# A change to a kernel

A Trainium2 kernel in raw Bass. Each change is traced through the code before it is run; then its result is given, and at the end why.

## The inputs

From the reference program:

~~~python
kernel_name = 'mk_adj_resnorm_d1_adj_r2_649efa'
_drawn_inputs = setup_inputs
def setup_inputs(seed: int=0):
    np.random.seed(seed)
    _w = jnp.asarray
    def _rec_inputs():
        import jax
        import jax.numpy as jnp
        _gk = jax.random.key(seed)
        x = -0.000929 + 1 * jax.random.normal(jax.random.fold_in(_gk, 1), (8192, 128), jnp.float32)
        _w = (1.0 + jnp.arange(8192, dtype=jnp.float32)) ** (-0.5)
        _w = _w / _w.mean()
        _pij = jnp.clip(0.00195312 * _w[:, None] * _w[None, :], 0.0, 1.0)
        _a = jax.random.uniform(jax.random.fold_in(_gk, 2), (8192, 8192)) < _pij
        _af = _a.astype(jnp.float32)
        adj = _af
        return (x, adj)
    x, adj = _rec_inputs()
    def _L0_gnn_setup():
        import jax, jax.numpy as jnp
        import numpy as np
        N, IN_DIM, OUT_DIM, HEADS = (2048, 128, 128, 4)
        D_K = OUT_DIM // HEADS
        NEG_SLOPE = 0.2
        key = jax.random.key(seed)
        k1, k2, k3, k4, k5 = jax.random.split(key, 5)
        H = jax.random.normal(k1, (N, IN_DIM), dtype=jnp.float32)
        A = jax.random.randint(k2, (N, N), 0, 2).astype(jnp.float32)
        W = jax.random.normal(k3, (OUT_DIM, IN_DIM), dtype=jnp.float32) * (1.0 / np.sqrt(IN_DIM))
        a_l = jax.random.normal(k4, (HEADS, D_K), dtype=jnp.float32) * 0.1
        a_r = jax.random.normal(k5, (HEADS, D_K), dtype=jnp.float32) * 0.1
        return {'H': H, 'A': A, 'W': W, 'a_l': a_l, 'a_r': a_r}
    _L0_gnn_all = _L0_gnn_setup()
    _L0_gnn_in = {k: v for k, v in _L0_gnn_all.items() if k in ('W', 'a_l', 'a_r')}
    del _L0_gnn_all
    return {'x': x, 'adj': adj, 'L0_gnn_W': _L0_gnn_in['W'], 'L0_gnn_a_l': _L0_gnn_in['a_l'], 'L0_gnn_a_r': _L0_gnn_in['a_r']}
def setup_inputs(seed=0):
    import zlib
    import numpy as np
    out = dict(_drawn_inputs(seed))
    spreads = {}
    factors = {}
    for name, (base, spread) in spreads.items():
        noise = np.random.default_rng([zlib.crc32(name.encode()), seed]).standard_normal(out[name].shape)
        drawn = base * np.exp(spread * noise) if base else spread * noise
        out[name] = jnp.asarray(drawn.astype(out[name].dtype))
    for name, factor in factors.items():
        out[name] = (out[name] * factor).astype(out[name].dtype)
    return out
~~~

## The kernel

This version passes the check below. Parts that the changes do not touch are left out, as marked.

~~~python
import numpy as np
import concourse.bass as bass
from concourse import mybir
from contextlib import ExitStack
def gat_kernel(nc, x, adj, W, a_l, a_r, out):
    fp32, bf16, fp8, i32 = mybir.dt.float32, mybir.dt.bfloat16, mybir.dt.float8e4, mybir.dt.int32
    ALU, ACT, AX = mybir.AluOpType, mybir.ActivationFunctionType, mybir.AxisListType
    P = 128
    N, D = x.shape
    H, DK = a_l.shape
    SLOPE, EPS = 0.2, 1e-5
    NT = N // P
    SUB = 8
    CI = SUB * P
    NC = N // CI
    NP = 2
    HP = H // NP
    STEPS = NT // 2
    Q = NC * NP * STEPS
    E = DK + 1
    S3 = 3 * E
    ITEMS = 2 * HP * SUB
    PB = 512 // S3
# ... lines 24 to 37 stand in the diff
    BIG = 2.0 ** 100
    BYTES = (0x30, 0x38, 0x38, 0x08)
# ... lines 40 to 56 stand in the diff
    ON_VECTOR = [0]
    for q in range(Q):
        ON_VECTOR.append(ON_VECTOR[q] + (on_scalar(q) < 4))
    COMPARES = [(i, h) for i in range(2) for h in range(HP)]
    ctx = ExitStack()
    with ctx:
        def sb(name, shape, dt):
            return ctx.enter_context(nc.sbuf_tensor(name, shape, dt))
        def sem(name):
            return ctx.enter_context(nc.semaphore(name))
        l_dram = nc.dram_tensor("l_scratch", [NC, H * SUB, P], fp32, kind="Internal").ap()
        v_dram = nc.dram_tensor("v_scratch", [NP, P, NT, VW], bf16, kind="Internal").ap()
        acache = sb("acache", [P, RING, CI], fp8)
        abuf = sb("abuf", [P, 2, SUB, JB * P], fp32)
        lrow = sb("lrow", [P, NP, HP, CI], fp32)
        bmask = sb("bmask", [P, 4, HP, 2, CI], fp8)
        cmask = sb("cmask", [P, 2, HP, 2, CI], fp8)
        vring = sb("vring", [P, 4, 2, VW], bf16)
        rtab = sb("rtab", [P, NT, 2 * H], fp32)
        uu = sb("uu", [P, NC, 2, H, SUB], fp32)
        identf = sb("identf", [P, P], fp32)
        pack = sb("pack", [P, P // 4], bf16)
        diag = sb("diag", [P, P // 4], i32)
        w_nat = sb("w_nat", [P, P], fp32)
        w_t = sb("w_t", [P, WH], fp32)
        acol = sb("acol", [P, 2], fp32)
        ablk = sb("ablk", [P, 2 * H], fp32)
        vt = sb("vt", [P, VS, G, 2 * HP, S3], bf16)
        acc = sb("acc", [P, ITEMS, E], fp32)
        dn = sb("dn", [P, ITEMS], fp32)
        den = sb("den", [P, ITEMS // 2], fp32)
        rden = sb("rden", [P, ITEMS // 2], fp32)
        wgt = sb("wgt", [P, ITEMS], fp32)
        st = sb("st", [P, SUB, 6], fp32)
        mv = sb("mv", [P, SUB, 2], fp32)
        epsc = sb("epsc", [P, 2 * SUB], fp32)
        vrs = sb("vrs", [P, SUB], fp32)
        nmr = sb("nmr", [P, SUB], fp32)
# ... lines 95 to 120 stand in the diff
        um = crow[:, 2 * NT * H:4 * NT * H].rearrange("p (b c h j) -> p b c h j", b=2, h=H, j=SUB)
        lcols = crow[:, 4 * NT * H:5 * NT * H]
        l_t = crow[:, 5 * NT * H:6 * NT * H].rearrange("p (a n) -> p a n", n=P)
        psum = ctx.enter_context(nc.psum_tensor("psum", [P, BANKS, 512], fp32))
# ... lines 125 to 137 stand in the diff
        v_in = [sem(f"v_in{k}") for k in range(4)]
        lrow_in, cmp_act, cmp_dve = [sem("lrow_in0"), sem("lrow_in1")], sem("cmp_act"), sem("cmp_dve")
        b_ready, c_ready, half_done, mm_done, bank_free = (sem(s) for s in ("b_ready", "c_ready", "half_done", "mm_done", "bank_free"))
        dn_step, pm_done, ov_done, mn_done, em_done = (sem(s) for s in ("dn_step", "pm_done", "ov_done", "mn_done", "em_done"))
        xr_in, z_done, o_done, st_done, mv_ready = (sem(s) for s in ("xr_in", "z_done", "o_done", "st_done", "mv_ready"))
        var_done, vrs_done, nmr_done, y_ready, y_stored = (sem(s) for s in ("var_done", "vrs_done", "nmr_done", "y_ready", "y_stored"))
        block = ctx.enter_context(nc.Block())
        def wait(eng, s, value):
            if not (isinstance(value, int) and value <= 0):
                eng.wait_ge(s, value)
        @block.sync
        def _(sp):
            def load_block(n):
                c, jb = n // BLOCKS, n % BLOCKS
                wait(sp, tr_done, JB // 2 * (n - 1))
                for half in range(2):
                    rows = adj[c * CI + half * CI // 2:c * CI + (half + 1) * CI // 2, jb * JB * P:(jb + 1) * JB * P]
                    sp.dma_start(abuf[:, n % 2, half * SUB // 2:(half + 1) * SUB // 2],
                                 rows.rearrange("(j p) m -> p j m", p=P)).then_inc(a_loaded[n % 2], 16)
            def load_lrow(c, p):
# ... lines 158 to 171 stand in the diff
                sp.wait_ge(v_lo, n + 1)
                sp.dma_start(v_dram[p, :, G * g:G * g + G], vt[:, n % VS].rearrange("q t i e -> q t (i e)")).then_inc(v_out[n % VS], 16)
            def as_bytes(rows, c, s):
                return rows[c * CI:(c + 1) * CI, :].rearrange("(j s w) d -> s w j d", s=4, w=P // 4)[s]
            def load_xr(c):
                wait(sp, z_done, c)
                if c == 0:
                    sp.wait_ge(v_lo, NP * NG)
                for s in range(4):
                    sp.dma_start(xr[s::4], as_bytes(x, c, s)).then_inc(xr_in, 16)
            def store_y(c):
                sp.wait_ge(y_ready, SUB * (c + 1))
                for s in range(4):
                    sp.dma_start(as_bytes(out, c, s), yout[s::4]).then_inc(y_stored, 16)
            sp.dma_start(w_nat[:, :], W[:, :]).then_inc(w_in, 16)
# ... lines 187 to 211 stand in the diff
                    loaded += 1
                turned += len(TURNED[q])
                if s == 3 and p == 1 and c < NC - 1:
# ... lines 215 to 226 stand in the diff
        @block.tensor
# ... lines 228 to 262 stand in the diff
                    pe.wait_ge(a_loaded[buf], 32 * (r // 4 + 1))
                wait(pe, evac_done, r)
                for i in range(2):
                    at = (2 * r + i) % JB
                    for j in range(SUB):
                        block_hi = abuf[:, buf, j, at * P:(at + 1) * P].bitcast(bf16)[:, 1::2]
                        last = nc.tensor.matmul(trp[:, i, j * P // 4:(j + 1) * P // 4], block_hi, pack[:, :], start=True, stop=True)
                last.then_inc(tr_done, 1)
            def step(q):
                c, p, s = WHERE[q]
                w = c * NP + p
                def product(mask, item, i, h, b, j):
                    bank, at = item // PB, item % PB
                    opening = s == 0 and i == 0 and at == 0
                    if opening:
# ... lines 278 to 285 stand in the diff
                        for j in range(SUB):
                            last = product(bmask[:, q % 4, h], h * SUB + j, i, h, 0, j)
                last.then_inc(half_done, 1)
                for r in TURNED[q]:
                    turn_pair(r)
                pe.wait_ge(c_ready, q + 1)
                for i in range(2):
                    for h in range(HP):
# ... lines 294 to 319 stand in the diff
                nc.scalar.copy(acache[:, at:at + 2].rearrange("p t n -> p (t n)").bitcast(i32),
                               trp.rearrange("p i n -> p (i n)")).then_inc(evac_done, 1)
            def part(n, e, src, done):
                dst = vt[:, n % VS].rearrange("p t i e -> p (t i) e")
                nc.scalar.copy(dst[:, :, e:e + E], src).then_inc(done, 1)
            def highest(n):
# ... lines 326 to 346 stand in the diff
                    last = nc.scalar.activation(bmask[:, q % 4, h, i], lrow[:, p, h], ACT.Relu,
                                                bias=rtab[:, t, H + hh:H + hh + 1], scale=BIG, saturate=False)
                last.then_inc(cmp_act, 1)
            def elu_exp(w):
                c, p = w // NP, w % NP
                mine = slice(p * HP * DK, (p + 1) * HP * DK)
                act.wait_ge(mn_done, w + 1)
                wait(act, y_stored, 4 * 16 * c)
# ... lines 355 to 358 left out
                    nc.scalar.activation(yout[:, j], zz[:, j], ACT.Identity, bias=nmr[:, j:j + 1],
                                         scale=vrs[:, j:j + 1]).then_inc(y_ready, 1)
            act.wait_ge(um_done, 1)
            for b in range(2):
# ... lines 363 to 368 stand in the diff
                    compare(q + 2)
# ... lines 370 to 380 stand in the diff
            elu_exp(NC * NP - 1)
            normalise(NC - 1, range(SUB))
        @block.vector
        def _(dve):
            dve.wait_ge(consts_zero, 1)
            dve.wait_ge(a_in, 32)
# ... lines 387 to 414 stand in the diff
            r_top = rmax.rearrange("p (o h) -> p o h", o=1).to_broadcast([P, NT, H])
# ... lines 416 to 465 stand in the diff
                at = (c * NT + 2 * s) % RING
                pair = words(acache[:, at:at + 2].rearrange("p t n -> p (t n)"))
                return pair.rearrange("p (o n) -> p o n", o=1).to_broadcast([P, HP, 2 * CI // 4])
            def mask_words(mask):
                return words(mask.rearrange("p h i n -> p h (i n)"))
            def add_diagonal(c, half):
                n = c * NT + SUB * c + 4 * half
                dve.wait_ge(evac_done, n // 2 + 2)
                row = words(acache.rearrange("p t n -> p (t n)"))
                at = (n % RING * CI + 4 * half * P) // 4
                loops = bass.AP(row.tensor, row.offset + at, [row.ap[0], [(CI + P) // 4, 4], [1, P // 4]])
                nc.vector.tensor_tensor(loops, loops, diag.rearrange("p (o n) -> p o n", o=1).to_broadcast([P, 4, P // 4]),
# ... lines 478 to 485 stand in the diff
                for i, h in COMPARES[on_scalar(q):]:
                    t, hh = 2 * s + i, p * HP + h
                    last = nc.vector.tensor_scalar(bmask[:, q % 4, h, i], lrow[:, p, h], rtab[:, t, hh:hh + 1], None,
                                                   ALU.is_ge, saturate=False)
                last.then_inc(cmp_dve, 1)
            def mask_b(q):
                c, p, s = WHERE[q]
                dve.wait_ge(evac_done, STEPS * c + s + 1)
                dve.wait_ge(cmp_act, q + 1)
                wait(dve, cmp_dve, ON_VECTOR[q + 1])
                if s >= 4 * c or p > 0:
                    dve.wait_ge(diag_done, 2 * c + (2 if p > 0 or s >= 4 * c + 2 else 1))
                m = mask_words(bmask[:, q % 4])
                nc.vector.tensor_tensor(m, m, adj_words(c, s), ALU.bitwise_and).then_inc(b_ready, 1)
            def mask_c(q):
                c, p, s = WHERE[q]
                dve.wait_ge(b_ready, q + 1)
                wait(dve, mm_done, q - 1)
                nc.vector.tensor_tensor(mask_words(cmask[:, q % 2]), adj_words(c, s), mask_words(bmask[:, q % 4]),
                                        ALU.bitwise_xor).then_inc(c_ready, 1)
            def add_parts(banks):
                for b in banks:
                    n = min(PB, ITEMS - b * PB)
                    nc.vector.tensor_reduce(acc[:, b * PB:b * PB + n],
                                            psum[:, b, 0:n * S3].rearrange("p (i s e) -> p i e s", s=3, e=E),
                                            AX.X, ALU.add).then_inc(bank_free, 1)
            def take_first_sums(w):
                dve.wait_ge(half_done, STEPS * (w + 1))
                add_parts(range(FIRST_BANKS))
            def take_last_sums(w):
                dve.wait_ge(mm_done, STEPS * (w + 1))
                add_parts(range(FIRST_BANKS, BANKS))
            def weights(w, part):
# ... lines 519 to 522 left out
                if part == 0:
                    dve.wait_ge(bank_free, BANKS * (w + 1))
                    if w == 0:
                        dve.wait_ge(uu_done, 2)
                    nc.vector.tensor_tensor(halves(dn[:, :]), acc[:, :, DK].rearrange("p (b i) -> p b i", b=2), u_c, ALU.mult).then_inc(dn_step, 1)
                if part == 1:
                    dve.wait_ge(dn_step, 4 * w + 1)
                    nc.vector.tensor_tensor(den[:, :], dn[:, 0:ITEMS // 2], dn[:, ITEMS // 2:ITEMS], ALU.add).then_inc(dn_step, 1)
# ... lines 531 to 553 left out
            def residual(c):
                dve.wait_ge(ov_done, NP * (c + 1))
                dve.wait_ge(xr_in, 4 * 16 * (c + 1))
                wait(dve, y_ready, SUB * c)
                nc.vector.scalar_tensor_tensor(zz[:, :], ov[:, :], 0.0, xr[:, :], ALU.max, ALU.add).then_inc(z_done, 1)
            def add_exp(c):
                dve.wait_ge(em_done, NP * (c + 1))
                dve.wait_ge(z_done, c + 1)
                nc.vector.scalar_tensor_tensor(zz[:, :], em[:, :], -1.0, zz[:, :], ALU.add, ALU.add).then_inc(o_done, 1)
            def statistics(c):
                dve.wait_ge(o_done, c + 1)
                for j in range(SUB):
                    last = nc.vector.bn_stats(st[:, j], zz[:, j])
                last.then_inc(st_done, 1)
            def moments(c):
                dve.wait_ge(st_done, c + 1)
                for j in range(SUB):
                    last = nc.vector.bn_aggr(mv[:, j], st[:, j])
                last.then_inc(mv_ready, 1)
# ... lines 573 to 581 stand in the diff
                mask_b(q)
                if s == 1 and w > 0:
# ... lines 584 to 614 stand in the diff
                        residual(c - 1)
                    if s == 6:
                        add_exp(c - 1)
                    if s == 7:
# ... lines 619 to 623 left out
            w = NC * NP - 1
            take_first_sums(w)
            take_last_sums(w)
            for part in range(4):
                weights(w, part)
# ... lines 629 to 631 left out
            residual(NC - 1)
            add_exp(NC - 1)
            statistics(NC - 1)
            moments(NC - 1)
            mean_part(NC - 1)
        @block.gpsimd
# ... lines 638 to 651 stand in the diff
                pool.wait_ge(var_done, c + 1)
                wait(pool, y_ready, SUB * c)
                nc.gpsimd.tensor_tensor(vrs[:, :], vrs[:, :], epsc[:, SUB:2 * SUB], ALU.pow).then_inc(vrs_done, 1)
_INS = ['x', 'adj', 'L0_gnn_W', 'L0_gnn_a_l', 'L0_gnn_a_r']
_OUTS = [((8192, 128), 'float32')]
def kernel(**inputs):
# ... lines 658 to 663 left out
    for name in _INS:
        a = _np.ascontiguousarray(inputs[name])
        arrays[f"in_{name}_dram"] = a
        args.append(nc.dram_tensor(f"in_{name}_dram", a.shape, _mybir.dt.from_np(a.dtype), kind="ExternalInput").ap())
    for i, (shape, dtype) in enumerate(_OUTS):
        dt = _mybir.dt.from_np(_np.dtype(dtype))
        args.append(nc.dram_tensor(f"out_{i}_dram", shape, dt, kind="ExternalOutput").ap())
# ... lines 671 to 674 left out
~~~

## The check

Each version is built for the chip and then run in the instruction-level simulator with its race detector on. The run must end, and the outputs must be finite and agree with the reference within bounds. A version can fail by a data race, a semaphore race, a deadlock, NaN or inf, wrong values, a read of memory that it has not written, or a refusal by the build. The simulator fills memory that was never written with NaN and refuses most reads of bytes that still belong to an earlier tile. The race detector takes semaphore waits and drains, with what follows from them, as order. Queue order serves between TensorE's matmuls and transposes, except in the row-tile case below; on another engine it does not order a compute instruction's write after an earlier compute instruction's read, whatever the distance. It also counts as data races, when nothing orders them, two engines on one PSUM bank and 32-partition quadrant, reads included; two matmuls from different row tiles of one tiling mode into one bank and quadrant; and two Pool instructions in which different Q7 cores both read or both write the same 16 partitions, the cores being counted from each operand's start partition. A wait on an engine's compute instruction covers its earlier compute instructions. Most reads of SBUF or PSUM bytes last written under another tensor's name are refused, padding included.

## Change 1, to the kernel above

~~~diff
--- before.py
+++ after.py
@@ -24,14 +24,16 @@
     BANKS = -(-ITEMS // PB)
     FIRST_BANKS = HP * SUB // PB
     VW = HP * 2 * S3
-    WH = H * E + 2 * H
+    WH = H * DK + 2 * H
+    WB = NT * HP * E
     JB = 4
     BLOCKS = NT // JB
     XG = NT // 4
     G = 8
     NG = NT // G
     EVERY_STEPS = STEPS // NG
-    AHEAD = 8
+    AHEAD = 4
+    XS = 8
     LEAD = 18
     RING = NT + 4
     VS = 3
@@ -40,17 +42,18 @@
     def step_no(c, p, s):
         return (c * NP + p) * STEPS + s
     def pairs_at(q):
-        if q < 24:
+        if q < STEPS + 2 - AHEAD:
             return [AHEAD + q]
-        if q % 2 or 26 < q < STEPS:
+        if q % 2 or q < STEPS:
             return []
-        r = (NT + q - 24) // 2 if q < STEPS else q // 2 + LEAD
-        return [r] if r < NC * STEPS else []
+        return [q // 2 + LEAD] if q // 2 + LEAD < NC * STEPS else []
     WHERE = [(c, p, s) for c in range(NC) for p in range(NP) for s in range(STEPS)]
     TURNED = [pairs_at(q) for q in range(Q)]
     assert [n for t in TURNED for n in t] == list(range(AHEAD, NC * STEPS))
     def on_scalar(q):
         c, p, s = WHERE[q]
+        if q < STEPS:
+            return 2 if s % 5 == 4 else 3
         if s in ((1, 3, 6, 8), (1, 3))[p]:
             return 4
         return 2 if s >= (9, 7)[p] and (s - (9, 7)[p]) % 4 == 0 else 3
@@ -95,26 +98,23 @@
         vv = sb("vv", [P, NT, H, 2], fp32)
         rmax1 = sb("rmax1", [P, H], fp32)
         rmax = sb("rmax", [P, H], fp32)
-        LATE = max(ITEMS * DK + 5 * SUB * D, (4 * G + NT) * HP * E)
+        VF = G * 2 * HP * E
+        LATE = max(ITEMS * DK + 5 * SUB * D, 2 * VF + WB)
         late = sb("late", [P, LATE], fp32)
         pm = late[:, 0:ITEMS * DK].rearrange("p (i d) -> p i d", d=DK)
         ov, mn, em, zz, xr = (late[:, ITEMS * DK + i * SUB * D:ITEMS * DK + (i + 1) * SUB * D].rearrange("p (j d) -> p j d", d=D)
                               for i in range(5))
         yout = em
-        VF = G * 2 * HP * E
-        WB = NT * HP * E
         whole = acache.rearrange("p t n -> p (t n)").bitcast(fp32)
-        wh = whole[:, (RING * CI) // 4 - NT * WH:].rearrange("p (t w) -> p t w", w=WH)
-        first = whole[:, (RING * CI) // 4 - NT * WH - 4 * VF:]
-        vf = [first[:, i * VF:(i + 1) * VF].rearrange("p (i e) -> p i e", e=E) for i in (0, 1)]
-        vr = [first[:, i * VF:(i + 1) * VF].rearrange("p (i e) -> p i e", e=E) for i in (2, 3)]
-        vf.append(late[:, 0:VF].rearrange("p (i e) -> p i e", e=E))
-        vr.append(late[:, VF:2 * VF].rearrange("p (i e) -> p i e", e=E))
-        wh_b = late[:, 2 * VF:2 * VF + WB].rearrange("p (t w) -> p t w", w=HP * E)
-        assert 2 * AHEAD * CI <= RING * CI - 4 * NT * WH - 16 * VF
+        x_t = whole[:, 4 * CI:4 * CI + N].rearrange("p (t n) -> p t n", n=P)
+        wh = [whole[:, RING * CI // 4 - WB:].rearrange("p (t w) -> p t w", w=HP * E),
+              late[:, 2 * VF:2 * VF + WB].rearrange("p (t w) -> p t w", w=HP * E)]
+        lrow_flat, acc_flat = lrow[:, 1].rearrange("p h n -> p (h n)"), acc.rearrange("p i e -> p (i e)")
+        vf = [lrow_flat[:, 0:VF].rearrange("p (i e) -> p i e", e=E), late[:, 0:VF].rearrange("p (i e) -> p i e", e=E)]
+        vr = [acc_flat.rearrange("p (i e) -> p i e", e=E), late[:, VF:2 * VF].rearrange("p (i e) -> p i e", e=E)]
+        assert VF == ITEMS * E and 4 * CI + N <= RING * CI // 4 - WB
         brow = bmask.rearrange("p s h i n -> p (s h i n)").bitcast(fp32)
-        xs = brow[:, 0:4 * 4 * P].rearrange("p (s j d) -> p s j d", s=4, d=P)
-        x_t = brow[:, 16 * P:24 * P].rearrange("p (s n) -> p s n", s=2)
+        xs = brow.rearrange("p (s j d) -> p s j d", s=XS, d=P)
         crow = cmask.rearrange("p s h i n -> p (s h i n)").bitcast(fp32)
         dr = crow[:, 0:NT * H].rearrange("p (t h) -> p t h", h=H)
         tl = crow[:, NT * H:2 * NT * H].rearrange("p (c h j) -> p c h j", h=H, j=SUB)
@@ -125,13 +125,14 @@
         trp = ctx.enter_context(nc.psum_tensor("trp", [P, 2, CI // 4], fp32))
         consts_zero, consts, w_in, a_in = sem("consts_zero"), sem("consts"), sem("w_in"), sem("a_in")
         w_tr, ablk_done, wa_done, wt_done = (sem(s) for s in ("w_tr", "ablk_done", "wa_done", "wt_done"))
-        x_in = [sem(f"x_in{s}") for s in range(4)]
-        x_tr, x_copied, wh_done, wh_copied = sem("x_tr"), sem("x_copied"), sem("wh_done"), sem("wh_copied")
+        x_in = [sem(f"x_in{s}") for s in range(XS)]
+        x_tr, wh_done, wh_copied = sem("x_tr"), sem("wh_done"), sem("wh_copied")
+        x_copied, lr_done, l_wide, l_wide_in = [sem("x_copied0"), sem("x_copied1")], sem("lr_done"), sem("l_wide"), sem("l_wide_in")
         rmax1_done, rmax_done, tab_step, um_done = sem("rmax1_done"), sem("rmax_done"), sem("tab_step"), sem("um_done")
         vv_done, uu_done, tl_done = sem("vv_done"), sem("uu_done"), sem("tl_done")
         l_tr, l_copied, l_stored, l_back = sem("l_tr"), sem("l_copied"), sem("l_stored"), sem("l_back")
         v_prod, v_hi, v_rest, v_mid, v_lo = (sem(s) for s in ("v_prod", "v_hi", "v_rest", "v_mid", "v_lo"))
-        wh_ones, wh_moved = sem("wh_ones"), sem("wh_moved")
+        wh_ones = sem("wh_ones")
         v_out = [sem(f"v_out{k}") for k in range(VS)]
         a_loaded = [sem("a_loaded0"), sem("a_loaded1")]
         tr_done, evac_done, pack_made, diag_done = sem("tr_done"), sem("evac_done"), sem("pack_made"), sem("diag_done")
@@ -158,14 +159,18 @@
                 if c > 0:
                     sp.wait_ge(cmp_act, step_no(c - 1, p, STEPS - 1) + 1)
                     sp.wait_ge(cmp_dve, ON_VECTOR[step_no(c - 1, p, STEPS - 1) + 1])
+                else:
+                    sp.wait_ge(l_stored, 16)
+                    sp.wait_ge(v_hi, NG)
+                    sp.wait_ge(v_rest, NG)
                 src = l_dram[c:c + 1, p * HP * SUB:(p + 1) * HP * SUB].rearrange("o i n -> o (i n)").to_broadcast([P, HP * CI])
                 sp.dma_start(lrow[:, p].rearrange("q h n -> q (h n)"), src).then_inc(lrow_in[p], 16)
             def load_v(q):
                 c, p, s = WHERE[q]
-                wait(sp, mm_done, q - 3)
-                if c == 0 and s % EVERY_STEPS == 0:
-                    n = p * NG + s // EVERY_STEPS
-                    sp.wait_ge(v_out[n % VS], 16 * (n // VS + 1))
+                sp.wait_ge(mm_done, q - 3)
+                if q == NP * STEPS:
+                    for n in range(NP * NG - VS, NP * NG):
+                        sp.wait_ge(v_out[n % VS], 16 * (n // VS + 1))
                 sp.dma_start(vring[:, q % 4], v_dram[p, :, 2 * s:2 * s + 2]).then_inc(v_in[q % 4], 16)
             def store_v(n):
                 p, g = n // NG, n % NG
@@ -187,25 +192,16 @@
             sp.dma_start(acol[:, 0:1], a_l.rearrange("h (k o) -> (h k) o", o=1)).then_inc(a_in, 16)
             sp.dma_start(acol[:, 1:2], a_r.rearrange("h (k o) -> (h k) o", o=1)).then_inc(a_in, 16)
             for g in range(XG):
-                wait(sp, x_tr, g - 3)
-                sp.dma_start(xs[:, g % 4], x[g * 4 * P:(g + 1) * 4 * P, :].rearrange("(j p) d -> p j d", p=P)).then_inc(x_in[g % 4], 16)
+                wait(sp, x_tr, g - XS + 1)
+                sp.dma_start(xs[:, g % XS], x[g * 4 * P:(g + 1) * 4 * P, :].rearrange("(j p) d -> p j d", p=P)).then_inc(x_in[g % XS], 16)
             load_block(0)
             load_block(1)
             sp.wait_ge(l_copied, 1)
             sp.dma_start(l_dram.rearrange("(a c) i p -> (c i) a p", a=2), l_t[:, :]).then_inc(l_stored, 16)
-            sp.wait_ge(l_stored, 16)
-            load_lrow(0, 0)
-            load_lrow(0, 1)
-            for g in range(NG):
-                if g in (1, 3, 5, 7):
-                    load_block({1: 2, 3: 3, 5: 4, 7: 5}[g])
-                store_v(g)
-            for q in range(3):
-                load_v(q)
-            loaded, turned = 6, AHEAD
+            loaded, turned = 2, AHEAD
             for q in range(Q):
                 c, p, s = WHERE[q]
-                if q + 3 < Q:
+                if NP * STEPS <= q + 3 < Q:
                     load_v(q + 3)
                 while loaded < NC * BLOCKS and JB // 2 * (loaded - 1) <= turned:
                     load_block(loaded)
@@ -215,12 +211,15 @@
                     load_lrow(c + 1, 0)
                 if s == 3 and p == 0 and c > 0:
                     load_lrow(c, 1)
-                if q < STEPS + 1 and s % EVERY_STEPS == 0 and q > 0:
-                    store_v(NG + q // EVERY_STEPS - 1)
-                if s == 16 and p == (0 if c else 1):
-                    if c > 0:
-                        store_y(c - 1)
+                if s == 26 and q < STEPS:
+                    load_lrow(0, 1)
+                if c == 0 and s % EVERY_STEPS == 1:
+                    store_v(q // EVERY_STEPS)
+                if c > 0 and p == 0 and s == 16:
+                    store_y(c - 1)
                     load_xr(c)
+                if s == 30 and q > STEPS and c == 0:
+                    load_xr(0)
             assert loaded == NC * BLOCKS
             store_y(NC - 1)
             sp.wait_ge(y_stored, 4 * 16 * NC)
@@ -228,35 +227,41 @@
         def _(pe):
             pe.wait_ge(consts, 1)
             pe.wait_ge(w_in, 16)
-            nc.tensor.transpose(psum[:, BANKS - 1, 0:P], w_nat[:, :], identf[:, :]).then_inc(w_tr, 1)
+            nc.tensor.transpose(psum[:, 6, 0:P], w_nat[:, :], identf[:, :]).then_inc(w_tr, 1)
             pe.wait_ge(ablk_done, 1)
-            nc.tensor.matmul(psum[:, BANKS - 2, 0:2 * H], w_nat[:, :], ablk[:, :], start=True, stop=True).then_inc(wa_done, 1)
+            nc.tensor.matmul(psum[:, 5, 0:2 * H], w_nat[:, :], ablk[:, :], start=True, stop=True).then_inc(wa_done, 1)
             pe.wait_ge(wt_done, 2)
+            def scores(g):
+                pe.wait_ge(x_copied[g % 2], g // 2 + 1)
+                for tile in range(4 * g, 4 * g + 4):
+                    last = nc.tensor.matmul(psum[:, 6, 2 * H * tile:2 * H * tile + 2 * H], x_t[:, tile], w_t[:, H * DK:WH],
+                                            start=(tile == 0), stop=True, skip_group_check=True)
+                if g == XG - 1:
+                    last.then_inc(lr_done, 1)
+            def wide_rows():
+                for h in range(HP):
+                    column = w_t[:, H * DK + h:H * DK + h + 1].to_broadcast([P, P])
+                    for half in range(2):
+                        rows = x_t[:, 4 * half:4 * half + 4].rearrange("d t (s w) -> d t w s", s=4)
+                        nc.tensor.matmul(psum[:, 2 + 2 * h + half, :], column, rows, start=True, stop=True).then_inc(l_wide, 1)
             def project(g):
-                pe.wait_ge(x_copied, g + 1)
-                wait(pe, wh_copied, 2 * (g - 1))
+                wait(pe, wh_copied, 4 * (g - 1))
                 for j in range(4):
-                    last = nc.tensor.matmul(psum[:, 2 + 2 * (g % 2) + j // 2, (j % 2) * WH:(j % 2 + 1) * WH],
-                                            x_t[:, g % 2, j * P:(j + 1) * P], w_t[:, :], start=(j % 2 == 0), stop=True,
-                                            skip_group_check=True)
+                    last = nc.tensor.matmul(psum[:, 2 + 2 * (g % 2) + j // 2, (j % 2) * H * DK:(j % 2 + 1) * H * DK],
+                                            x_t[:, 4 * g + j], w_t[:, 0:H * DK], start=(j % 2 == 0), stop=True, skip_group_check=True)
                 last.then_inc(wh_done, 1)
             for g in range(XG):
-                pe.wait_ge(x_in[g % 4], 16 * (g // 4 + 1))
-                wait(pe, x_copied, g - 1)
+                pe.wait_ge(x_in[g % XS], 16 * (g // XS + 1))
+                wait(pe, x_copied[g % 2], g // 2)
                 for j in range(4):
-                    last = nc.tensor.transpose(psum[:, g % 2, j * P:(j + 1) * P], xs[:, g % 4, j], identf[:, :])
+                    last = nc.tensor.transpose(psum[:, g % 2, j * P:(j + 1) * P], xs[:, g % XS, j], identf[:, :])
                 last.then_inc(x_tr, 1)
                 if g > 0:
-                    project(g - 1)
-            project(XG - 1)
-            pe.wait_ge(tab_step, 1)
-            for a in range(2):
-                last = nc.tensor.transpose(psum[:, BANKS - 1, a * P:(a + 1) * P], lcols[:, a * P:(a + 1) * P], identf[:, :])
-            last.then_inc(l_tr, 1)
-            pe.wait_ge(l_copied, 1)
-            for a in range(2):
-                last = nc.tensor.transpose(psum[:, BANKS - 2, a * P:(a + 1) * P], l_t[:, a], identf[:, :])
-            last.then_inc(l_back, 1)
+                    scores(g - 1)
+                if g == 3:
+                    wide_rows()
+            scores(XG - 1)
+            pe.wait_ge(l_wide_in, 4)
             def turn_pair(r):
                 buf = r // 2 % 2
                 if r % 2 == 0:
@@ -278,8 +283,16 @@
                         wait(pe, bank_free, BANKS * (w - 1) + bank + 1)
                     col = (h * 2 + b) * S3
                     return nc.tensor.matmul(psum[:, bank, at * S3:(at + 1) * S3], mask[:, i, j * P:(j + 1) * P],
-                                            vring[:, q % 4, i, col:col + S3], start=opening, stop=True, skip_group_check=True)
-                pe.wait_ge(v_in[q % 4], 16 * (q // 4 + 1))
+                                            values(i, col), start=opening, stop=True, skip_group_check=True)
+                def values(i, col):
+                    if c == 0:
+                        n = q // EVERY_STEPS
+                        return vt[:, n % VS, 2 * (q % EVERY_STEPS) + i].rearrange("p k w -> p (k w)")[:, col:col + S3]
+                    return vring[:, q % 4, i, col:col + S3]
+                if c == 0:
+                    pe.wait_ge(v_lo, q // EVERY_STEPS + 1)
+                else:
+                    pe.wait_ge(v_in[q % 4], 16 * ((q - NP * STEPS) // 4 + 1))
                 pe.wait_ge(b_ready, q + 1)
                 for i in range(2):
                     for h in range(HP):
@@ -294,26 +307,61 @@
                         for j in range(SUB):
                             last = product(cmask[:, q % 2, h], (HP + h) * SUB + j, i, h, 1, j)
                 last.then_inc(mm_done, 1)
+            def turn_l():
+                pe.wait_ge(tab_step, 1)
+                for a in range(2):
+                    last = nc.tensor.transpose(psum[:, 0, a * P:(a + 1) * P], lcols[:, a * P:(a + 1) * P], identf[:, :])
+                last.then_inc(l_tr, 1)
+            def turn_l_back():
+                pe.wait_ge(l_copied, 1)
+                for a in range(2):
+                    last = nc.tensor.transpose(psum[:, 1, a * P:(a + 1) * P], l_t[:, a], identf[:, :])
+                last.then_inc(l_back, 1)
             pe.wait_ge(pack_made, 1)
-            for r in range(AHEAD):
+            for g in range(XG):
+                project(g)
+                if g == 1:
+                    turn_l()
+                if g == 4:
+                    turn_l_back()
+                if g in (6, 9):
+                    turn_pair(g // 3 - 2)
+            for r in range(2, AHEAD):
                 turn_pair(r)
-            pe.wait_ge(wh_copied, 2 * XG)
+            pe.wait_ge(wh_copied, 4 * XG)
             pe.wait_ge(tl_done, 1)
             for q in range(Q):
                 step(q)
         @block.scalar
         def _(act):
-            for g in range(XG):
+            for g in range(1, XG, 2):
+                act.wait_ge(x_tr, g + 1)
+                nc.scalar.copy(x_t[:, 4 * g:4 * g + 4].rearrange("p t n -> p (t n)"), psum[:, g % 2, :]).then_inc(x_copied[1], 1)
+                if g in (5, 7):
+                    for half in range(2):
+                        k = g - 5 + half
+                        act.wait_ge(l_wide, k + 1)
+                        nc.scalar.copy(lrow[:, 0, k // 2, half * CI // 2:(half + 1) * CI // 2], psum[:, 2 + k, :]).then_inc(l_wide_in, 1)
+            act.wait_ge(wh_ones, 2)
+            def copy_wh(g):
                 act.wait_ge(wh_done, g + 1)
                 for b in range(2):
-                    nc.scalar.copy(wh[:, 4 * g + 2 * b:4 * g + 2 * b + 2, :],
-                                   psum[:, 2 + 2 * (g % 2) + b, 0:2 * WH].rearrange("p (t w) -> p t w", w=WH)).then_inc(wh_copied, 1)
+                    both = psum[:, 2 + 2 * (g % 2) + b, 0:2 * H * DK].rearrange("p (t h d) -> p t h d", t=2, h=H)
+                    at = 4 * g + 2 * b
+                    for p in range(NP):
+                        nc.scalar.copy(wh[p][:, at:at + 2].rearrange("p t (h e) -> p t h e", e=E)[:, :, :, 0:DK],
+                                       both[:, :, p * HP:(p + 1) * HP]).then_inc(wh_copied, 1)
+            copy_wh(0)
+            copy_wh(1)
             act.wait_ge(tab_step, 3)
             for b, scale in enumerate((1.0, SLOPE)):
                 nc.scalar.activation(vv[:, :, :, b], dr[:, :, :], ACT.Exp, scale=scale).then_inc(vv_done, 1)
             def evacuate(r):
                 act.wait_ge(tr_done, r + 1)
-                if 2 * r >= RING:
+                if 2 * r < RING:
+                    last_group = ((r + 1) * 2 * CI // 4 - 1 - (RING * CI // 4 - WB)) // (G * HP * E)
+                    wait(act, v_prod, last_group + 1)
+                else:
                     before = r - RING // 2
                     act.wait_ge(c_ready, step_no(before // STEPS, 1, before % STEPS) + 1)
                 at = 2 * r % RING
@@ -326,21 +374,30 @@
                 act.wait_ge(v_prod, n + 1)
                 if n >= VS:
                     act.wait_ge(v_out[n % VS], 16 * (n // VS))
-                part(n, 0, vf[n % 2 if n < NG else 2], v_hi)
+                    act.wait_ge(mm_done, EVERY_STEPS * (n - VS + 1))
+                part(n, 0, vf[n // NG], v_hi)
             def middle(n):
                 act.wait_ge(v_rest, n + 1)
-                part(n, E, vr[n % 2 if n < NG else 2], v_mid)
-            for g in range(NG + 1):
-                if g < NG:
-                    highest(g)
-                if g > 0:
-                    middle(g - 1)
-                    if g - 1 < AHEAD:
-                        evacuate(g - 1)
+                part(n, E, vr[n // NG], v_mid)
+            copy_wh(2)
+            highest(0)
+            copy_wh(3)
+            copy_wh(4)
+            middle(0)
+            copy_wh(5)
+            copy_wh(6)
+            evacuate(0)
+            copy_wh(7)
+            copy_wh(8)
+            highest(1)
+            copy_wh(9)
+            evacuate(1)
+            for g in range(10, XG):
+                copy_wh(g)
             def compare(q):
                 c, p, s = WHERE[q]
-                if s == 0:
-                    act.wait_ge(lrow_in[p], 16 * (c + 1))
+                if s == 0 and (p > 0 or c > 0):
+                    act.wait_ge(lrow_in[p], 16 * (c + p))
                 wait(act, mm_done, q - 3)
                 for i, h in COMPARES[:on_scalar(q)]:
                     t, hh = 2 * s + i, p * HP + h
@@ -363,6 +420,8 @@
                 nc.scalar.activation(uu[:, :, b], um[:, b], ACT.Exp).then_inc(uu_done, 1)
             compare(0)
             compare(1)
+            for r in range(2, AHEAD):
+                evacuate(r)
             for q in range(Q):
                 c, p, s = WHERE[q]
                 if q + 2 < Q:
@@ -370,11 +429,11 @@
                 if q > 0:
                     for n in TURNED[q - 1]:
                         evacuate(n)
-                if q < STEPS and s % EVERY_STEPS == 1:
-                    highest(NG + s // EVERY_STEPS)
-                if q < STEPS and s % EVERY_STEPS == 3:
-                    middle(NG + s // EVERY_STEPS)
-                if s == 5 and q > STEPS:
+                if q % EVERY_STEPS == 1 and q // EVERY_STEPS + 1 < NP * NG:
+                    middle(q // EVERY_STEPS + 1)
+                if q % EVERY_STEPS == 3 and q // EVERY_STEPS + 2 < NP * NG:
+                    highest(q // EVERY_STEPS + 2)
+                if q > STEPS and s == (30 if c == 0 else 5):
                     elu_exp(c * NP + p - 1)
                 if c > 0 and p == 0 and s in (12, 13, 14, 15):
                     normalise(c - 1, (2 * s - 24, 2 * s - 23))
@@ -387,28 +446,26 @@
             for h in range(H):
                 last = nc.vector.tensor_copy(ablk[h * DK:(h + 1) * DK, h:h + H + 1:H], acol[h * DK:(h + 1) * DK, :])
             last.then_inc(ablk_done, 1)
-            dve.wait_ge(consts_zero, 3)
+            dve.wait_ge(consts_zero, 2)
             dve.wait_ge(w_tr, 1)
-            nc.vector.tensor_copy(w_t[:, 0:H * E].rearrange("p (h e) -> p h e", e=E)[:, :, 0:DK],
-                                  psum[:, BANKS - 1, 0:P].rearrange("p (h d) -> p h d", d=DK)).then_inc(wt_done, 1)
+            nc.vector.tensor_copy(w_t[:, 0:H * DK], psum[:, 6, 0:P]).then_inc(wt_done, 1)
             dve.wait_ge(wa_done, 1)
-            nc.vector.tensor_copy(w_t[:, H * E:WH], psum[:, BANKS - 2, 0:2 * H]).then_inc(wt_done, 1)
+            nc.vector.tensor_copy(w_t[:, H * DK:WH], psum[:, 5, 0:2 * H]).then_inc(wt_done, 1)
             dve.wait_ge(consts, 1)
             for s, byte in enumerate(BYTES):
                 rows = slice(32 * s, 32 * s + 32)
                 nc.vector.tensor_scalar(pack[rows, :], identf[rows, rows], float(byte << 8 * s), None, ALU.mult)
                 last = nc.vector.tensor_scalar(diag[rows, :], identf[rows, rows], float(byte << 8 * s), None, ALU.mult)
             last.then_inc(pack_made, 1)
-            for g in range(XG):
+            for g in range(0, XG, 2):
                 dve.wait_ge(x_tr, g + 1)
-                wait(dve, wh_done, g - 1)
-                nc.vector.tensor_copy(x_t[:, g % 2], psum[:, g % 2, :]).then_inc(x_copied, 1)
-            dve.wait_ge(wh_copied, 2 * XG)
-            l_all, r_all = wh[:, :, H * E:H * E + H], wh[:, :, H * E + H:WH]
+                nc.vector.tensor_copy(x_t[:, 4 * g:4 * g + 4].rearrange("p t n -> p (t n)"), psum[:, g % 2, :]).then_inc(x_copied[0], 1)
+            dve.wait_ge(lr_done, 1)
+            lr = psum[:, 6, :].rearrange("p (t w) -> p t w", w=2 * H)
+            l_all, r_all = lr[:, :, 0:H], lr[:, :, H:2 * H]
+            nc.vector.tensor_reduce(rmax1[:, :], r_all.rearrange("p t h -> p h t"), AX.X, ALU.max).then_inc(rmax1_done, 1)
             nc.vector.tensor_copy(lcols.rearrange("p (c h j) -> p c h j", h=H, j=SUB),
                                   l_all.rearrange("p (c j) h -> p c h j", j=SUB)).then_inc(tab_step, 1)
-            nc.vector.tensor_reduce(rmax1[:, :], r_all.rearrange("p t h -> p h t"), AX.X, ALU.max).then_inc(rmax1_done, 1)
-            nc.vector.memset(wh[:, :, 0:H * E].rearrange("p t (h e) -> p t h e", e=E)[:, :, :, DK], 1.0).then_inc(wh_ones, 1)
             nc.vector.tensor_scalar(rtab[:, :, 0:H], r_all, -1.0, None, ALU.mult)
             nc.vector.tensor_scalar(rtab[:, :, H:2 * H], r_all, BIG, None, ALU.mult).then_inc(tab_step, 1)
             dve.wait_ge(rmax_done, 1)
@@ -416,50 +473,45 @@
             nc.vector.tensor_tensor(dr[:, :, :], r_all, r_top, ALU.subtract).then_inc(tab_step, 1)
             dve.wait_ge(l_tr, 1)
             nc.vector.tensor_copy(l_t.rearrange("p a (w s) -> p a s w", s=4),
-                                  psum[:, BANKS - 1, 0:2 * P].rearrange("p (a s w) -> p a s w", a=2, s=4)).then_inc(l_copied, 1)
+                                  psum[:, 0, 0:2 * P].rearrange("p (a s w) -> p a s w", a=2, s=4)).then_inc(l_copied, 1)
             nc.vector.memset(epsc[:, 0:SUB], EPS)
             nc.vector.memset(epsc[:, SUB:2 * SUB], -0.5)
             dve.wait_ge(vv_done, 2)
             def weigh(n):
                 p, g = n // NG, n % NG
-                to = vf[n % 2 if n < NG else 2]
-                wait(dve, v_rest, n - (1 if n < NG else 0))
-                wait(dve, v_hi, n - (1 if n < NG else 0))
-                if n == NG:
-                    dve.wait_ge(wh_moved, 1)
-                w4 = (wh_b if p else wh)[:, G * g:G * g + G, 0:HP * E].rearrange("p t (h e) -> p t h e", e=E)
-                v5 = to.rearrange("p (t h b) e -> p t h b e", h=HP, b=2)
+                if g > 0:
+                    dve.wait_ge(v_rest, n)
+                    dve.wait_ge(v_hi, n)
+                if p == 0:
+                    dve.wait_ge(wh_copied, 8 * (g + 1))
+                w4 = wh[p][:, G * g:G * g + G].rearrange("p t (h e) -> p t h e", e=E)
+                v5 = vf[p].rearrange("p (t h b) e -> p t h b e", h=HP, b=2)
                 for b in range(2):
                     vb = vv[:, G * g:G * g + G, p * HP:(p + 1) * HP, b].rearrange("p t (h o) -> p t h o", o=1).to_broadcast([P, G, HP, E])
                     last = nc.vector.tensor_tensor(v5[:, :, :, b], w4, vb, ALU.mult)
                 last.then_inc(v_prod, 1)
             def rest(n):
-                k = n % 2 if n < NG else 2
                 dst = vt[:, n % VS].rearrange("p t i e -> p (t i) e")
                 dve.wait_ge(v_hi, n + 1)
-                wait(dve, v_mid, n - (1 if n < NG else 0))
-                wait(dve, v_lo, n - (1 if n < NG else 0))
-                nc.vector.tensor_tensor(vr[k], vf[k], dst[:, :, 0:E], ALU.subtract).then_inc(v_rest, 1)
+                if n % NG > 0:
+                    dve.wait_ge(v_mid, n)
+                    dve.wait_ge(v_lo, n)
+                nc.vector.tensor_tensor(vr[n // NG], vf[n // NG], dst[:, :, 0:E], ALU.subtract).then_inc(v_rest, 1)
             def lowest(n):
-                k = n % 2 if n < NG else 2
                 dst = vt[:, n % VS].rearrange("p t i e -> p (t i) e")
                 dve.wait_ge(v_mid, n + 1)
-                nc.vector.tensor_tensor(dst[:, :, 2 * E:S3], vr[k], dst[:, :, E:2 * E], ALU.subtract).then_inc(v_lo, 1)
+                nc.vector.tensor_tensor(dst[:, :, 2 * E:S3], vr[n // NG], dst[:, :, E:2 * E], ALU.subtract).then_inc(v_lo, 1)
             weigh(0)
-            for g in range(NG):
-                if g + 1 < NG:
-                    weigh(g + 1)
-                rest(g)
-                if g > 0:
-                    lowest(g - 1)
-            lowest(NG - 1)
+            rest(0)
             dve.wait_ge(l_back, 1)
-            l_rows = psum[:, BANKS - 2, 0:2 * P].rearrange("p (c h j) -> p c h j", h=H, j=SUB)
+            l_rows = psum[:, 1, 0:2 * P].rearrange("p (c h j) -> p c h j", h=H, j=SUB)
             top = rmax.rearrange("p (o h q) -> p o h q", o=1, q=1).to_broadcast([P, NC, H, SUB])
             nc.vector.tensor_tensor(tl, l_rows, top, ALU.add).then_inc(tl_done, 1)
+            weigh(1)
             dve.wait_ge(tl_done, 1)
             nc.vector.tensor_scalar(um[:, 0], tl, 1.0 - SLOPE, 0.0, ALU.mult, ALU.min)
             nc.vector.tensor_scalar(um[:, 1], tl, SLOPE - 1.0, 0.0, ALU.mult, ALU.min).then_inc(um_done, 1)
+            lowest(0)
             def words(ap):
                 return ap.bitcast(i32)
             def adj_words(c, s):
@@ -478,8 +530,10 @@
                                         ALU.bitwise_or).then_inc(diag_done, 1)
             def compare(q):
                 c, p, s = WHERE[q]
-                if s == 0:
-                    dve.wait_ge(lrow_in[p], 16 * (c + 1))
+                if q == 0:
+                    dve.wait_ge(l_wide_in, 4)
+                elif s == 0:
+                    dve.wait_ge(lrow_in[p], 16 * (c + p))
                 if on_scalar(q) == 4:
                     return
                 wait(dve, mm_done, q - 3)
@@ -573,9 +627,8 @@
             def mean_part(c):
                 dve.wait_ge(vrs_done, c + 1)
                 nc.vector.scalar_tensor_tensor(nmr[:, :], mv[:, :, 0], -1.0, vrs[:, :], ALU.mult, ALU.mult).then_inc(nmr_done, 1)
+            compare(0)
             add_diagonal(0, 0)
-            add_diagonal(0, 1)
-            compare(0)
             for q in range(Q):
                 c, p, s = WHERE[q]
                 w = c * NP + p
@@ -584,31 +637,31 @@
                     weights(w - 1, 0)
                 if s == 2 and w > 0:
                     weights(w - 1, 2)
-                if s == 3 and w > 0:
+                if w > 0 and s == (28 if w == 1 else 3):
                     weigh_sums(w - 1)
-                if s == 4 and w > 0:
+                if w > 0 and s == (29 if w == 1 else 4):
                     lower(w - 1)
                 if q + 1 < Q:
                     compare(q + 1)
                 if s == 0 and w > 0:
                     take_first_sums(w - 1)
                 mask_c(q)
-                if q <= STEPS and s % EVERY_STEPS == 0:
-                    if q > 0:
-                        lowest(NG + q // EVERY_STEPS - 1)
-                    if q < STEPS:
-                        weigh(NG + q // EVERY_STEPS)
-                if q < STEPS and s % EVERY_STEPS == 2:
-                    rest(NG + s // EVERY_STEPS)
+                if q % EVERY_STEPS == 0 and q // EVERY_STEPS + 1 < NP * NG:
+                    rest(q // EVERY_STEPS + 1)
+                if q % EVERY_STEPS == 2:
+                    if q // EVERY_STEPS + 1 < NP * NG:
+                        lowest(q // EVERY_STEPS + 1)
+                    if q // EVERY_STEPS + 2 < NP * NG:
+                        weigh(q // EVERY_STEPS + 2)
                 if s == 0 and w > 0:
                     take_last_sums(w - 1)
-                if c > 0 and p == 0 and s in (4 * c - 1, 4 * c + 1):
+                if p == 0 and s in (4 * c - 1, 4 * c + 1):
                     add_diagonal(c, (s - 4 * c + 1) // 2)
                 if s == 1 and w > 0:
                     weights(w - 1, 1)
                 if s == 2 and w > 0:
                     weights(w - 1, 3)
-                if s == 3 and w > 0:
+                if w > 0 and s == (28 if w == 1 else 3):
                     add_halves(w - 1)
                 if p == 0 and c > 0:
                     if s == 5:
@@ -638,14 +691,13 @@
         def _(pool):
             nc.gpsimd.memset(ablk[:, :], 0.0).then_inc(consts_zero, 1)
             nc.gpsimd.memset(identf[:, :], 0.0).then_inc(consts_zero, 1)
-            nc.gpsimd.memset(w_t[:, :], 0.0).then_inc(consts_zero, 1)
             pool.wait_ge(consts_zero, 2)
             nc.gpsimd.affine_select(out=identf[:, :], in_=identf[:, :], compare_op=ALU.not_equal, fill=1.0, base=0,
                                     pattern=[[-1, P]], channel_multiplier=1).then_inc(consts, 1)
+            for p in range(NP):
+                nc.gpsimd.memset(wh[p].rearrange("p t (h e) -> p t h e", e=E)[:, :, :, DK], 1.0).then_inc(wh_ones, 1)
             pool.wait_ge(rmax1_done, 1)
             nc.gpsimd.partition_all_reduce(rmax[:, :], rmax1[:, :], P, bass.bass_isa.ReduceOp.max).then_inc(rmax_done, 1)
-            pool.wait_ge(wh_ones, 1)
-            nc.gpsimd.tensor_copy(wh_b[:, :, :], wh[:, :, HP * E:H * E]).then_inc(wh_moved, 1)
             for c in range(NC):
                 pool.wait_ge(mv_ready, c + 1)
                 nc.gpsimd.tensor_tensor(vrs[:, :], mv[:, :, 1], epsc[:, 0:SUB], ALU.add).then_inc(var_done, 1)
~~~

### Trace

1. Hunks in order.
 - Constants: WH 136, WB 4224, AHEAD 4, XS 8. `pairs_at` and `on_scalar` change.
 - Buffers: `x_t` and `wh[0]` go in `acache`, `wh[1]` in `late`, `vf[0]` in `lrow[:, 1]`, `vr[0]` in `acc`. `xs` fills `bmask`.
 - Semaphores: `x_in` becomes 8, `x_copied` two. `lr_done`, `l_wide`, `l_wide_in` are new and `wh_moved` goes.
 - SP: `load_lrow`, `load_v`, the prologue and the times of `store_v`, `load_xr`, `load_lrow(0, 1)`.
 - PE: scores in bank 6, wide rows in banks 2-5, l in banks 0 and 1, chunk 0 values from `vt`.
 - ACT: x copies, `copy_wh`, interleaved evacuation, new times of `highest`, `middle`, `elu_exp`.
 - DVE: tables read from bank 6, weigh/rest/lowest spread over chunk 0, late `weigh_sums`.
 - Pool: memset of the ones columns.

2. Sizes. NT=64, STEPS=32, NG=8, EVERY_STEPS=4, E=33, VF=1056=ITEMS*E. `whole` has 17408 fp32. `x_t` is 4096..12288 and `wh[0]` starts at 13184, so they are disjoint. `late` needs max(6144, 2112+4224=6336). `xs` takes 4096 fp32, exactly `bmask`. `pairs_at` yields 4..33 for q=0..29, then 34 at q=32, up to 255, as the assert requires.

3. Can evacuation overwrite `wh[0]` too early? Pair r covers fp32 512r..512r+511. For r=25, last_group=127//528=0, so ACT waits v_prod 1. For r=33 it is 4223//528=7, so it waits v_prod 8. `weigh(7)` comes at q=22 and `evacuate(33)` at q=30. `x_t` begins at pair 8, which PE turns after project(15), so `tr_done` orders it.

4. Prologue on PE. Group g's transpose waits `x_copied[g % 2]` >= g//2, which frees the bank of g-2. Scores put 64*8=512 columns in bank 6. Only tile 0 has start, so the later columns find clear bits and overwrite, as the Trainium skill's PSUM page describes. Wide rows need tiles 0-7, and scores(1) and scores(2) have waited for them. Their order t, w, s matches the `(w s)` layout of `l_t`. ACT moves banks 2-5 and PE waits `l_wide_in` 4 before projecting there.

5. Does the projection interleave hang? Each group gives four `wh_copied`, and project(g) waits 4(g-1). `weigh(0)` waits 8, given by copy_wh(0) and (1), both before `highest(0)`. `turn_l_back` after project(4) needs `l_copied`, which DVE gives before `weigh(0)`. `turn_pair(0)` and (1) follow projects 6 and 9, and ACT copies those groups before evacuating. PE's turn of pair 3 waits evac_done 3, which ACT gives after compare(1). Nothing circular stands here.

6. Ones columns: Pool's memsets raise `wh_ones` to 2 and ACT waits for it before `copy_wh`. The wait of `weigh` on `wh_copied` inherits that. Every byte of `wh` has a writer.

7. Aliases in chunk 0. `load_lrow(0, 1)` waits `v_hi` 8 and `v_rest` 8 before overwriting `vf[0]`. `acc` is first reduced at q=32, after `lowest(7)` at q=26, and `mask_c`'s wait on DVE's own `b_ready` covers older DVE reads. `vf[1]` is last read by rest(15) at q=56 and `vr[1]` by lowest(15) at q=58. `weigh_sums(0)` comes at q=60. `load_xr(0)` waits `v_lo` 16, which covers `weigh(15)`.

8. Who orders the source of the l store? `l_t` is crow 1280..1536, inside `cmask[:, 1]` (fp32 1024..2047). SP issues `sp.dma_start(l_dram..., l_t[:, :]).then_inc(l_stored, 16)`. Formerly SP waited l_stored before the lrow loads, and both compares waited for those. Now compare(0) waits `l_wide_in` and SP waits l_stored only at q=26. `mask_c(1)` writes `cmask[:, 1]` after b_ready 2; mask_b(1) waits evac_done 2, cmp_act 2, cmp_dve and diag_done 1. None of these follows from l_stored. The DMA page gives completion order only through the semaphore, so this pair is unordered. In time the small store was issued long before, so its data would probably come out right; the detector could still object.

9. Diagonal: `add_diagonal(0, 1)` now runs at q=1 and waits evac_done 4, which ACT's evacuations of 2 and 3 before its loop supply. mask_b(2) waits diag_done 2. In order.

10. Block loads: at q=0, loaded=2 and 3 satisfy 2(loaded-1)<=4 and wait tr_done 2 and 4, both met before step 0. At q=2, block 4 waits tr_done 6, given by steps 0 and 1. These progress.

11. SP's v traffic at the seam. The loop opens with `if NP * STEPS <= q + 3 < Q: load_v(q + 3)`, so the first call is load_v(64) at q=61. It waits mm_done 61, then runs `for n in range(NP * NG - VS, NP * NG)`, n=13,14,15, waiting `v_out[n % VS]` at 16*(n//VS+1). For n=15 that is v_out[0] >= 96.

12. Who supplies 96? `v_out[0]` rises only in store_v of n=0,3,6,9,12,15, six times 16. The one remaining call is `if c == 0 and s % EVERY_STEPS == 1: store_v(q // EVERY_STEPS)`. n=0 is at q=1, n=12 at q=49, and n=15 at q=61, since s=29 and 29%4=1. In that iteration `load_v(64)` stands at the top and `store_v(15)` below it, on the same SP program. At the wait v_out[0] is 80. SP cannot reach the instruction that adds the last 16.

13. Does another engine rescue it? No other line increments `v_out`. n=13 (q=53) and n=14 (q=57) were stored already; only n=15 is missing. PE finishes chunk 0 from `vt`, then stops at step 64 on `v_in[0]` >= 16, because load_v(64) was never issued. ACT and DVE run out behind mm_done. The old code issued its stores before the dependent loads, so this cycle is new.

14. Weighing. The self-wait of SP at q=61 is certain on every schedule and needs no interpretation of the detector. The unordered read of `l_t` against `mask_c(1)` lies earlier in the program and could be reported first as a data race, so it is the main rival. The forecast is a hang: SP waits for v_out[0] 96, which its own later `store_v(15)` should give.

Verdict before the run: it deadlocks (chance of passing: 2 in 100).

### Result

The version failed with a data race.

~~~text
RaceCondition: Single-core race (core 0)
WRITE(cmask) without proper synchronization with prior op READ(cmask) that updates l_stored to 16, but this WRITE only waited on l_stored >= 0. The prior op is SDMA packets on HWDGE queue of SP (qSPDynamicHW) engines 0,1,2,3,4,5,6,7,8,9,10,11,12,13,14,15 (#23 on engine 0).
Prior Instruction I-84 :  SP DMACopy wait:S[l_copied]>=1 out=[dt.float32@l_scratch_set:[[128, 128], [16384, 2], [1, 128]]] in=[dt.float32@cmask_set+1280:[[2048, 128], [128, 2], [1, 128]]] queue=qSPDynamicHW mode=Copy oob_is_err=True cce_op=AluOpType.bypass single_packet=False ant_dge_precooked=True  update:S[l_stored]+=16
Current Instruction I-43857 : DVE TensorTensor wait:S[b_ready]>=2 out=[dt.int32@cmask_set+1024:[[2048, 128], [1, 1024]]] in=[dt.int32@acache_set+512:[[17408, 128], [0, 2], [1, 512]], dt.int32@bmask_set+1024:[[4096, 128], [1, 1024]]] op=AluOpType.bitwise_xor  update:S[c_ready]++1
~~~

## Trying a fix

Step 8 found it: I-84 is SP's store of `l_t` from cmask+1280, I-43857 is `mask_c(1)` writing cmask+1024, which holds only `b_ready` >= 2 and nothing of `l_stored`. Steps 11 to 13 found a second fault, mended too: `load_v(64)` stands ahead of `store_v(15)`.

~~~diff
--- before.py
+++ after.py
@@ -202,4 +202,6 @@
             for q in range(Q):
                 c, p, s = WHERE[q]
+                if c == 0 and s % EVERY_STEPS == 1:
+                    store_v(q // EVERY_STEPS)
                 if NP * STEPS <= q + 3 < Q:
                     load_v(q + 3)
@@ -214,6 +216,4 @@
                 if s == 26 and q < STEPS:
                     load_lrow(0, 1)
-                if c == 0 and s % EVERY_STEPS == 1:
-                    store_v(q // EVERY_STEPS)
                 if c > 0 and p == 0 and s == 16:
                     store_y(c - 1)
@@ -556,4 +556,6 @@
                 dve.wait_ge(b_ready, q + 1)
                 wait(dve, mm_done, q - 1)
+                if q == 1:
+                    dve.wait_ge(l_stored, 16)
                 nc.vector.tensor_tensor(mask_words(cmask[:, q % 2]), adj_words(c, s), mask_words(bmask[:, q % 4]),
                                         ALU.bitwise_xor).then_inc(c_ready, 1)
~~~

The DVE now waits for the store's full 16 before it first writes `cmask[:, 1]`; that store needs only `l_copied`, so no cycle arises. `store_v(15)` now precedes the wait for `v_out[0]` 96, and its `v_lo` 16 comes from `lowest(15)` at q=58. Blocks already loaded cover every pair those steps turn. What remains is the part the run never reached: the later aliases in `late`, `lrow` and `acc`, partly resting on left-out lines. Chance of passing: 84 in 100.

The patched version passed the check.

The run confirms that both mends together pass the check; neither was run alone, and the patched version was not run on a chip. The wait cures the race.

"Needs only `l_copied`" is false: SP first passes `x_tr` waits up to 8. "First writes `cmask[:, 1]`" is false too: DVE earlier filled `lcols` and `l_t` there.

## Why change 1 failed

The deciding rule is the check's: between a DMA's read and a later write by the DVE, only semaphore waits and drains, with what follows from them, count as order. The Trainium skill's DMA page agrees: the completion semaphore is the ordering an author has. Before, SP's wait ahead of `load_lrow(0, 0)` protected the scratch view, since both `compare(0)` waited for that load. The hazard is real on a chip; whether the read would still be running there is not shown by a run.

The trace in hindsight. The forecast was wrong, though step 8 had the exact pair and the lost wait. It softened this to "the detector could still object", because the data "would probably come out right", and step 14 ranked the hang above it. The stated check counts order by waits and drains, not elapsed time, so the missing chain was itself enough, and `mask_c` at q=1 comes far before SP's wait at q=61.

Steps 11 and 12 and the self-wait of step 13 still hold by the code. Step 13 errs on ACT: `compare(67)` needs only `mm_done` 64, which chunk 0 gives, and ACT then stops in `evacuate(50)` at `tr_done` 51, because PE turns pair 50 only in step 64. In step 8, of the two `compare(0)` only the DVE's waits `l_wide_in`; ACT's does not. In the failing version this hang is not run, as the race stopped it first. The patched version does not have it: there `store_v(q // EVERY_STEPS)` stands above `load_v(q + 3)`.

To carry over. When a change replaces a DMA-fed buffer by an on-chip copy, list every order that the removed load's semaphore carried, including the release of scratch views that another DMA still reads. A proven missing order met at an early step ranks before a hang at a later one.
